# A change to a kernel

A Trainium2 kernel in raw Bass. Each change is traced through the code before it is run; then its result is given, and at the end why.

## The inputs

The reference program's inputs, by name, type and shape:

~~~text
x: float32 [64, 32, 512]
cond_128: float32 [64, 128]
fside_S_0: float32 [32]
L0_cond_W0: float32 [128, 128]
L0_cond_b0: float32 [128]
L0_cond_W1: float32 [128, 128]
L0_cond_b1: float32 [128]
L0_cond_W2: float32 [128, 8]
L0_cond_b2: float32 [8]
L0_cond_weight: float32 [8, 32, 32, 1]
L0_cond_bias_k: float32 [8, 32]
L0_attn_in_proj_w: float32 [10304, 512]
L0_attn_conv_weight: float32 [6144, 4]
L0_attn_conv_bias: float32 [6144]
L0_attn_dt_bias: float32 [64]
L0_attn_A_log: float32 [64]
L0_attn_D: float32 [64]
L0_attn_norm_weight: float32 [4096]
L0_attn_out_proj_w: float32 [512, 4096]
L0_cond2_weight: float32 [32, 8, 9]
L0_cond2_c_weight: float32 [32, 128]
L0_ffn_weight: float32 [512, 512]
L0_ffn_bias: float32 [512]
L0_ffn_centroids: float32 [64, 512]
L0_ffn_assignments: int32 [512]
~~~

## The kernel

This version passes the check below. Parts that the changes do not touch are left out, as marked.

~~~python
from contextlib import ExitStack
import concourse.bass as bass
from concourse import mybir
from concourse.alu_op_type import AluOpType as ALU
F32 = mybir.dt.float32
FR = mybir.dt.float32r
I32 = mybir.dt.int32
ACT = mybir.ActivationFunctionType
AX = mybir.AxisListType
NT = 16
NS = 32
XP = 520
RW = 3
RO = 2
# ... lines 15 to 27 stand in the diff
    def __init__(self, sem, events=(0,), step=1):
        self.sem = sem
        self.value = {event: step * (n + 1) for n, event in enumerate(events)}
# ... lines 31 to 34 left out
    def wait_ge(self, signal, event=0):
        value = signal.value[event]
        if self.passed.get(signal, 0) < value:
            self.engine.wait_ge(signal.sem, value)
            self.passed[signal] = value
def bc(a, *shape):
    return a.to_broadcast(list(shape))
def f(a):
    return a.bitcast(F32)
# ... lines 44 to 47 left out
def summed(n, i):
# ... lines 49 to 54 stand in the diff
                          w_ffn, b_ffn, asg, x2s, out):
    ctx = ExitStack()
    with ctx:
        def sb(name, shape, dt=F32):
            return ctx.enter_context(nc.sbuf_tensor(name, shape, dt))
        def signal(name, events=(0,), step=1):
            return Signal(ctx.enter_context(nc.semaphore("s_" + name)), events, step)
        acc = sb("acc", [128, NT, XP])
        xh = sb("xh", [128, 4, 1024], FR)
        xl = sb("xl", [128, 4, 1024], FR)
        wh = sb("wh", [128, 10, 512], FR)
        wl = sb("wl", [128, 10, 512], FR)
# ... lines 67 to 85 left out
        Lt = sb("Lt", [128, 1024])
# ... lines 87 to 89 left out
        yq = sb("yq", [128, 512])
        yg = sb("yg", [128, 512])
        ysum = sb("ysum", [128, 256])
        vr = sb("vr", [128, 4])
        rs = sb("rs", [128, 4])
        mh = sb("mh", [128, 2])
        C = sb("C", [128, C_END])
        P = sb("P", [128, P_END])
        AW = sb("AW", [128, NT, 32])
        bd2 = sb("bd", [128, 3, 128])
        abh2 = sb("ab", [64, 3, 128], FR)
# ... lines 101 to 107 stand in the diff
        avh = yh[:, :, :].rearrange("p b t -> p (b t)")
        avl = yl[:, :, :].rearrange("p b t -> p (b t)")
        xs = big[:, 0:2048].rearrange("p (j t) -> p j t", j=4)
# ... lines 111 to 116 left out
        yss = big[:, 7168:7680].rearrange("p (i t) -> p i t", i=4)
        pmx = gmt[:, 2, :]
        ident = C[:, C_ID:C_ID + 128]
# ... lines 120 to 122 left out
        W0, W1, eT, W2 = gin_t[:, 0:128], gin_t[:, 128:256], gin_t[:, 256:320], gin_t[:, 320:328]
        h1, h2 = yg[:, 0:64], yg[:, 64:128]
        b2t, bkt, attT = sm[:, 0:8], pb[0:8, 0:32], pb[0:8, 64:128]
        lg, eb, att, nm1, sm1, rc1 = sm[:, 8:16], sm[:, 16:24], sm[:, 24:32], sm[:, 32:33], sm[:, 33:34], sm[:, 34:35]
# ... lines 127 to 133 stand in the diff
        fh = xhf[:, 0:2304].rearrange("p (k c) -> p k c", k=4)
        fl = xlf[:, 0:2304].rearrange("p (k c) -> p k c", k=4)
        rwf = rw[:, :, :].rearrange("p a b -> p (a b)")
# ... lines 137 to 149 stand in the diff
            if T < LATE + 4:
# ... lines 151 to 163 stand in the diff
        turns = [(n, m) for n in range(NS) for m in range(10)]
        conved = [(n, m) for n in range(NS) for m in range(6)]
        groups = [(n, g[-1]) for n in range(NS) for g in sums(n)]
        blocks = range(4)
# ... lines 168 to 179 stand in the diff
        mlp, mlp_act = signal("mlp", range(3)), signal("mlpa", range(2))
# ... lines 181 to 184 left out
        cx_pe, cx_ok, w4_ok = signal("cx"), signal("cxm", range(3)), signal("w4")
# ... lines 186 to 196 left out
        proj_ok, evac_ok = signal("proj", turns), signal("ev", turns)
        tap, silu_ok = signal("tap", [(n, m, i) for n, m in conved for i in range(3)]), signal("silu", conved)
        xsd_ok = signal("xsd", tiles)
        av_hi, av_lo = signal("avh", range(NS)), signal("avl", range(NS))
        seg_ok, L_ok = signal("seg", [(n, r) for n in range(NS) for r in range(2)]), signal("L", [(n, r) for n in range(NS) for r in range(2)])
        T_ok = signal("T", [(n, i) for n in range(NS) for i in (1, 3)])
        G_ok, G_masked = signal("G", range(NS)), signal("Gm", range(NS))
        dtx_ok, M_ok, Y_ok = signal("dtx", tiles), signal("M", tiles), signal("Y", tiles)
        y_ok, yg_ok, yq_ok = signal("y", tiles), signal("yg", tiles), signal("yq", tiles)
        y_hi, y_lo, ys1, ys2 = signal("yh", tiles), signal("yl", tiles), signal("ys1", tiles), signal("ys2", tiles)
        S_ok, var_ok, rs_ok = signal("S", groups), signal("var", groups), signal("rs", groups)
# ... lines 208 to 214 stand in the diff
        dense_ok = signal("dn", [(T, c) for T in range(LATE) for c in (0, 1)] + [(T, 1) for T in range(LATE, NT)]
                          + [(T, 0) for T in range(LATE, NT)])
        top, top_neg, f_exp, f_rec = signal("fm", range(NT)), signal("fn", range(NT)), signal("se", range(NT)), signal("frc", range(NT))
        q_ok, res_ok = signal("q", range(NT)), signal("res", range(LATE))
        late_bias, late_dense, late_sum = (signal(k, range(LATE, NT)) for k in ("bq", "dq", "base"))
        pmx_turn, cols_ok, rsel_ok, rsel2_ok, rows_ok = signal("pt"), signal("cs", range(2)), signal("rsel"), signal("rsel2"), signal("rows")
        apart_sel, apart_add = signal("sel2", range(APART)), signal("add", range(APART))
        order_out = (4, 5, 0, 6, 10, 7, 1, 11, 8, 12, 2, 9, 13, 14, 3, 15)
        chosen, stored = signal("fin", [T for T in order_out if T >= APART]), signal("st", order_out, 16)
        def sync_program(e):
            sp = Once(e)
            e.dma_start(gin_t, gin).then_inc(ld_g.sem, 16)
            e.dma_start(P[:, :], prm).then_inc(ld_p.sem, 16)
            e.dma_start(C[:, :], cst).then_inc(ld_c.sem, 16)
            e.dma_start(b2t, b2).then_inc(ld_b2.sem, 16)
# ... lines 230 to 243 stand in the diff
                sp.wait_ge(w_hi, divmod(q - RW, 10))
                e.dma_start(rw[:, q % RW, :], w_in[10 * (u % 8) + m]).then_inc(ld_w[q % RW].sem, 16)
            def load_o(u, j):
                q = 4 * u + j
                if q >= RO:
                    sp.wait_ge(o_lo, divmod(q - RO, 4))
                    sp.wait_ge(o_hi, divmod(q - RO, 4))
                e.dma_start(ro[:, q % RO, :], w_out[4 * (u % 8) + j]).then_inc(ld_o[q % RO].sem, 16)
            def store_x2(T):
                sp.wait_ge(acc_ok, last_acc(T))
                sp.wait_ge(pad, 1)
# ... lines 255 to 270 stand in the diff
                for j in range(4):
# ... lines 272 to 275 left out
                if u == 8:
                    for T in range(8):
                        store_x2(T)
            sp.wait_ge(w_lo, (15, 9))
            for k in (0, 1):
# ... lines 281 to 301 stand in the diff
            sp.wait_ge(stored, order_out[-1])
        def tensor_program(e):
            pe = Once(e)
            def keep_busy(times):
                pe.wait_ge(ones)
                for _ in range(times):
                    e.matmul(PS[:, PP[0], :], yh[:, 0, 0:128], yh[:, 0, :], start=True, stop=True)
            def mix_tile(T, n):
                bd, bank = bd2[:, T % 3, :], X_bank(T)
# ... lines 311 to 323 left out
                if n >= 1:
                    pe.wait_ge(dtx_ok, (n - 1, 3))
                for b, first in ((abh2, True), (abl2, False)):
# ... lines 327 to 333 stand in the diff
                a = 512 * (b % 2)
# ... lines 335 to 339 left out
                else:
                    pe.wait_ge(dtx_ok, ({1: 0, 2: 15, 3: 16}[b], 1))
                i = 0
                for k in range(4):
                    for w, v in ((wdh, xh), (wdh, xl), (wdl, xh)):
                        mm = e.matmul(PS[0:64, PT, :], w[:, 64 * k:64 * k + 64], v[:, k, a:a + 512], start=(i == 0), stop=(i == 11))
                        i += 1
                mm.then_inc(D_ok.sem, 1)
            def dt_turn(b, n):
# ... lines 349 to 353 left out
                for i, src in enumerate((dr[:, 0:128], dr[:, 128:256], da[:, 0:128], da[:, 128:256])):
                    mm = e.transpose(PS[:, SEG[0], 128 * i:128 * i + 128], src, ident)
# ... lines 356 to 416 left out
            def G_all(n):
# ... lines 418 to 422 left out
                for i in range(4):
                    for q in range(4):
                        a = 128 * i + 32 * q
                        mm = e.matmul(PS[32 * q:32 * q + 32, PG, 32 * i:32 * i + 32], Bs[:, a:a + 32], Cs[:, a:a + 32],
                                      start=True, stop=True)
                mm.then_inc(G_ok.sem, 1)
            def Y(n, i):
# ... lines 430 to 441 left out
                for h in range(8):
                    for q in range(2):
                        c, p, a = 64 * (h % 2), slice(64 * q, 64 * q + 64), 256 * r + 64 * (h // 2)
                        mm = e.matmul(PS[c:c + 64, PY[q], a:a + 64], dtx[p, r, 64 * h:64 * h + 64], Mb[p, r, h], start=True, stop=True)
                mm.then_inc(Y_ok.sem, 1)
            def S(n, group):
                pe.wait_ge(ys2, (n, group[-1]))
                if group[0] == 0:
                    if n:
# ... lines 451 to 462 stand in the diff
                pe.wait_ge(y_hi, (n, i))
                pe.wait_ge(y_lo, (n, i))
                pe.wait_ge(o_lo, (u, 3))
                if i == 0:
# ... lines 467 to 476 stand in the diff
                        mm = e.matmul(PS[:, O_bank(n, i), :], v[:, r, 128 * j:128 * j + 128], w[:, j, :], start=(q == 0), stop=(q == 11))
                        q += 1
                mm.then_inc(O_ok.sem, 1)
# ... lines 480 to 486 stand in the diff
                    proj(n, m)
# ... lines 488 to 511 left out
                    if m == 9:
# ... lines 513 to 547 stand in the diff
                pe.wait_ge(f_lo01, 1)
# ... lines 549 to 562 stand in the diff
                        mm = e.matmul(PS[:, ffn_bank(T, c), 0:288], x3_slot(v, T)[:, 128 * k:128 * k + 128],
                                      w[:, k, 288 * c:288 * c + 288], start=(q == 0), stop=(q == 11))
                        q += 1
                mm.then_inc(ff_ok.sem, 1)
            keep_busy(4)
            pe.wait_ge(ld_g)
            e.matmul(PS[:, PT, 0:64], W0, eT, start=True, stop=True).then_inc(mlp.sem, 1)
# ... lines 570 to 578 left out
            e.matmul(PS[:, PY[0], 0:128], C[0:64, C_R:C_R + 128], cb[0:64, 1, 0:128], start=True, stop=True).then_inc(mix.sem, 1)
            e.transpose(PS[0:8, PY[1], 0:64], att, C[0:64, C_ID:C_ID + 64]).then_inc(mix.sem, 1)
            keep_busy(1)
            pe.wait_ge(mix_out, 1)
            e.matmul(PS[0:64, PG, 64:96], attT, bkt, start=True, stop=True).then_inc(mix.sem, 1)
# ... lines 584 to 586 left out
            keep_busy(4)
# ... lines 588 to 609 stand in the diff
                if step - 2 < LATE:
                    ffn(step - 2, 0)
            ffn(LATE, 0)
            pe.wait_ge(pmx_ok, NT - 1)
            pe.wait_ge(x3_lo, NT - 1)
            e.transpose(PS[0:64, PT, 0:128], pmx, ident).then_inc(pmx_turn.sem, 1)
            pe.wait_ge(cols_ok, 1)
            pe.wait_ge(hot)
            e.matmul(PS[:, PG, :], csel, ohf, start=True, stop=True).then_inc(rsel_ok.sem, 1)
# ... lines 619 to 621 left out
        def scalar_program(e):
# ... lines 623 to 639 left out
            def dt_first(b):
                bias = P[0:64, P_DTB:P_DTB + 1]
# ... lines 642 to 722 left out
            def stage(n):
                b = BLOCK_AT.get(n)
                for m in range(10):
# ... lines 726 to 757 left out
                        mixed_hi(4 * b + m - 2)
# ... lines 759 to 777 stand in the diff
                if T >= 2:
                    act.wait_ge(pmx_ok, T - 2)
                e.activation(PS[:, FB[r][1], 288:352], PS[:, FB[r][1], 224:288], ACT.Exp, bias=s4[:, 2 + r:3 + r], scale=10.0,
# ... lines 781 to 803 left out
            x3_biased(0)
            x3_biased(1)
# ... lines 806 to 822 stand in the diff
            e.copy(rows, PS[:, PT, :]).then_inc(rows_ok.sem, 1)
        def vector_program(e):
            dve = Once(e)
            def mixing_weights(T, c):
                n = c - T
                attp = PS[:, PY[0], 0:128].rearrange("p (t k) -> p t k", t=16)
# ... lines 829 to 833 left out
            def mix_operands(T):
# ... lines 835 to 843 left out
                for b, src, done in ((abh2, agbh, ab_hi), (abl2, agbl, ab_lo)):
                    e.tensor_tensor(b[:, T % 3, :].rearrange("p (b o) -> p b o", b=4),
                                    bc(f(src).rearrange("p (u o) -> p u o", u=1), 64, 4, 32),
                                    bc(C[0:64, C_ID + 4 * T:C_ID + 4 * T + 4].rearrange("p (b o) -> p b o", o=1), 64, 4, 32),
                                    ALU.mult).then_inc(done.sem, 1)
            def mixed_lo(T):
                a = 128 * (T % 8)
                src = PS[:, X_bank(T), :].rearrange("p (k t) -> p k t", k=4)
                dve.wait_ge(x_hi, T)
                e.tensor_tensor(xl[:, :, a:a + 128], src, f(xh[:, :, a:a + 128]), ALU.subtract).then_inc(x_lo.sem, 1)
            def side_inputs():
# ... lines 855 to 866 stand in the diff
                    if k == 0:
                        dve.wait_ge(d_exp, b)
                        op = e.tensor_scalar(da[:, :], x_, 2.0, None, ALU.add)
# ... lines 870 to 944 left out
            def y_out(n, i):
# ... lines 946 to 958 left out
                dve.wait_ge(y_ok, (n, i))
                dve.wait_ge(evac_ok, (n, 9))
                if (n, i) >= (0, 2):
                    dve.wait_ge(y_lo, before(n, i))
                e.tensor_tensor(ygb[r].rearrange("p (j t) -> p j t", j=4), y[:, r, :].rearrange("p (j t) -> p j t", j=4),
                                gate[:, :, a:a + 128], ALU.mult).then_inc(yg_ok.sem, 1)
            def variance(n, group):
                a, b, last = group[0], group[-1] + 1, (n, group[-1])
# ... lines 967 to 973 stand in the diff
                dve.wait_ge(O_ok, (n, i))
                dve.wait_ge(rs_ok, (n, summed(n, i)))
# ... lines 976 to 983 stand in the diff
                for m in range(10):
# ... lines 985 to 1034 left out
                        split_o_lo(n // 2, m - 6)
                    if b is not None and 2 <= m <= 5:
# ... lines 1037 to 1043 stand in the diff
                if T == 0:
# ... lines 1045 to 1048 left out
                e.tensor_tensor(spots[T][:, a:b], PS[:, ffn_bank(T, c), 0:b - a], bB[:, a:b], ALU.add).then_inc(dense_ok.sem, 1)
            def ffn_rows(T):
# ... lines 1051 to 1068 left out
                dve.wait_ge(pmx_ok, T - 1)
                e.scalar_tensor_tensor(out=pmx, in0=exq, scalar=rc, in1=pmx, op0=ALU.mult, op1=ALU.max).then_inc(pmx_ok.sem, 1)
                e.tensor_scalar(qs[:, T:T + 1], rc, 0.01, None, ALU.is_gt).then_inc(q_ok.sem, 1)
                if T == NT - 1:
                    dense(T, 1)
                if T >= LATE:
                    return
                dve.wait_ge(q_ok, T)
# ... lines 1077 to 1083 stand in the diff
                if T >= LATE:
                    dve.wait_ge(ff_ok, (T, 0))
                    dve.wait_ge(late_sum, T)
                    e.scalar_tensor_tensor(out=d[:, 0:288], in0=PS[:, ffn_bank(T, 0), 0:288], scalar=qs[:, T:T + 1],
                                           in1=d[:, 0:288], op0=ALU.mult, op1=ALU.add).then_inc(dense_ok.sem, 1)
                    dve.wait_ge(rsel_ok)
                    dve.wait_ge(dense_ok, (T, 0))
                else:
# ... lines 1092 to 1104 stand in the diff
            dve.wait_ge(mlp, 2)
            dve.wait_ge(ld_b2)
            e.tensor_tensor(lg, PS[0:64, PT, 0:8], b2t, ALU.add).then_inc(soft.sem, 1)
            dve.wait_ge(soft, 0)
            e.tensor_reduce(nm1, lg, AX.X, ALU.max, negate=True).then_inc(soft.sem, 1)
# ... lines 1110 to 1140 left out
            e.tensor_scalar(scol[:, :], s4[:, 1:2], -1.0, None, ALU.mult).then_inc(rate_in.sem, 1)
# ... lines 1142 to 1147 left out
            decayed(END, 2)
# ... lines 1149 to 1155 stand in the diff
            for k in (2, 3):
                dve.wait_ge(f_hi, k)
                e.tensor_tensor(fl[:, k, :], raws[k], f(fh[:, k, :]), ALU.subtract).then_inc(f_lo23.sem, 1)
# ... lines 1159 to 1165 stand in the diff
            e.tensor_scalar(ohf, asf, C[0:64, C_IOTA:C_IOTA + 1], None, ALU.is_equal).then_inc(hot.sem, 1)
            e.memset(pmx, 0.0).then_inc(pmx_ok.sem, 1)
            for step in range(2, NT + 2):
                if step <= NT:
                    x3_low(step - 1)
                ffn_rows(step - 2)
            dve.wait_ge(pmx_turn)
            e.tensor_reduce(sm[:, 40:41], PS[0:64, PT, 0:128], AX.X, ALU.max).then_inc(cols_ok.sem, 1)
# ... lines 1174 to 1178 left out
        def gpsimd_program(e):
# ... lines 1180 to 1249 left out
            def late_base(T):
                d, row = spots[T], qs[:, T:T + 1]
                pool.wait_ge(q_ok, T)
                e.tensor_tensor(d[:, 0:288], bB[:, 0:288], bc(row, 128, 288), ALU.mult).then_inc(late_bias.sem, 1)
                pool.wait_ge(dense_ok, (T, 1))
                e.tensor_tensor(d[:, 288:512], d[:, 288:512], bc(row, 128, 224), ALU.mult).then_inc(late_dense.sem, 1)
# ... lines 1256 to 1262 stand in the diff
                pool.wait_ge(res_ok, T)
# ... lines 1264 to 1270 stand in the diff
            mixing_weights(1)
# ... lines 1272 to 1296 left out
def kernel(x, cond_128, fside_S_0, L0_cond_W0, L0_cond_b0, L0_cond_W1, L0_cond_b1, L0_cond_W2, L0_cond_b2,
           L0_cond_weight, L0_cond_bias_k, L0_attn_in_proj_w, L0_attn_conv_weight, L0_attn_conv_bias, L0_attn_dt_bias,
           L0_attn_A_log, L0_attn_D, L0_attn_norm_weight, L0_attn_out_proj_w, L0_cond2_weight, L0_cond2_c_weight,
           L0_ffn_weight, L0_ffn_bias, L0_ffn_centroids, L0_ffn_assignments):
    import numpy as np
    import concourse.bacc as bacc
# ... lines 1303 to 1314 stand in the diff
    for g in range(8):
# ... lines 1316 to 1322 stand in the diff
        cc += [4096 + 128 * g, 5120 + 128 * g] + [512 * g + 128 * j for j in range(4)]
    cwp = np.stack([cw[c:c + 128] for c in cc], axis=1).reshape(128, 192)
    cbp = np.stack([cb[c:c + 128] for c in cc], axis=1)
    Dp = np.repeat(A(L0_attn_D), 64).reshape(32, 128).T
# ... lines 1327 to 1333 stand in the diff
    same = seq[:, None] == seq[None, :]
    cst = np.zeros((128, C_END), np.float32)
    cst[:, C_ID:C_ID + 128] = np.eye(128)
# ... lines 1337 to 1344 stand in the diff
    cst[:, C_V:C_V + 32] = s[:, None] <= np.arange(32)[None, :]
    cst[:, C_B4:C_B4 + 4] = seq[:, None] == np.arange(4)[None, :]
# ... lines 1347 to 1358 stand in the diff
    maps, args = {}, []
    for name, a in arrays.items():
        a = np.ascontiguousarray(a)
        maps[f"in_{name}"] = a
        args.append(nc.dram_tensor(f"in_{name}", a.shape, mybir.dt.from_np(a.dtype), kind="ExternalInput").ap())
    o = nc.dram_tensor("out_x", (16, 128, 512), F32, kind="ExternalOutput").ap()
# ... lines 1365 to 1368 stand in the diff
~~~

## The check

Each version is built for the chip and then run in the instruction-level simulator with its race detector on. The run must end, and the outputs must be finite and agree with the reference within bounds. A version can fail by a data race, a semaphore race, a deadlock, NaN or inf, wrong values, a read of memory that it has not written, or a refusal by the build. The simulator fills memory that was never written with NaN and refuses most reads of bytes that still belong to an earlier tile. The race detector takes semaphore waits and drains, with what follows from them, as order. Queue order serves between TensorE's matmuls and transposes, except in the row-tile case below; on another engine it does not order a compute instruction's write after an earlier compute instruction's read, whatever the distance. It also counts as data races, when nothing orders them, two engines on one PSUM bank and 32-partition quadrant, reads included; two matmuls from different row tiles of one tiling mode into one bank and quadrant; and two Pool instructions in which different Q7 cores both read or both write the same 16 partitions, the cores being counted from each operand's start partition. A wait on an engine's compute instruction covers its earlier compute instructions. Most reads of SBUF or PSUM bytes last written under another tensor's name are refused, padding included.

## Change 1, to the kernel above

~~~diff
--- before.py
+++ after.py
@@ -15,13 +15,13 @@
 LATE, APART = 10, 4
 END = NS - 1
 C_ID, C_U, C_GM, C_WM, C_ONE, C_R, C_V, C_B4, C_T16, C_IOTA, C_END = 0, 128, 256, 384, 512, 640, 768, 800, 804, 820, 821
-P_CW, P_CB, P_D, P_NW, P_B0, P_B1, P_DTB, P_AL, P_FS, P_END = 0, 192, 240, 272, 304, 305, 306, 307, 308, 309
+P_CW, P_CB, P_D, P_NW, P_B0, P_B1, P_DTB, P_AL, P_FS, P_END = 0, 192, 240, 272, 304, 305, 306, 307, 308, 312
 ATANH = (0.3333333366025886, 0.19999853166420317, 0.14296178984803795, 0.10853288028800023, 0.11612164156967222)
 GELU_IN = 128 + 128 + 64 + 8
 PP, PT, PG, PY, PO = (0, 1, 2), 6, 3, (4, 5), (7, 7, 5, 4)
 SEG = (7, 4)
 TB = ((PO[2], PT), (PT, PO[0]))
-FB = ((SEG[0], PP[2]), PY)
+FB = ((SEG[0], PY[0]), (SEG[0], PY[1]))
 BLOCK_AT = {0: 1, 15: 2, 16: 3}
 TURNED = {0: 0, 1: 1, 16: 2, 17: 3}
 class Signal:
@@ -49,6 +49,8 @@
     return next(g[-1] for g in sums(n) if i in g)
 def before(n, i, back=2):
     return divmod(4 * n + i - back, 4)
+def phases(a):
+    return a.rearrange("p (f j) -> p f j", f=4)
 def last_acc(T):
     return 16 * (T // 8) + 14 + (T // 4) % 2, T % 4
 def adaln_attn_ffn_kernel(nc, x, emb, gin, b2, wbank, biask, w_in, w_dt, w_out, prm, cst, cw4, ctxw,
@@ -101,7 +103,7 @@
         sm = sb("sm", [64, 64])
         scol = sb("scol", [128, 1])
         w4 = sb("w4", [128, 3, 32])
-        cxb = sb("cxb", [128, NT])
+        cxb = sb("cxb", [128, 4, NT])
         s4 = sb("s4", [128, 8])
         qs = sb("qs", [128, NT])
         PS = ctx.enter_context(nc.psum_tensor("PS", [128, 8, 512], F32))
@@ -127,7 +129,7 @@
         attx = cb[0:64, 1, 0:128].rearrange("p (t k) -> p t k", t=16)
         attr = big[:, 4096:4224].rearrange("p (t k) -> p t k", t=16)
         wb = big[:, 4224:4480].rearrange("p (o k) -> p o k", o=32)
-        cxt = yq[:, 128:192].rearrange("p (t b) -> p t b", b=4)
+        cxt = yq[:, 0:256].rearrange("p (t b) -> p t b", b=4)
         dt_max, dt_x = pb[:, 0:256], pb[:, 256:512]
         xhf = xh[:, :, :].rearrange("p a b -> p (a b)")
         xlf = xl[:, :, :].rearrange("p a b -> p (a b)")
@@ -137,13 +139,15 @@
         rof = ro[:, :, :].rearrange("p a b -> p (a b)")
         raws = (rwf[:, 0:576], rwf[:, 576:1152], rof[:, 0:576], cb[:, :, :].rearrange("p a b -> p (a b)")[:, 0:576])
         bB = pb[:, :]
-        asi, asf, ohf = xs[0:64, 2, :].bitcast(I32), xs[0:64, 3, :], Lt[0:64, 0:512]
+        asi, asf, ohf = Lt[0:64, 512:1024].bitcast(I32), y[0:64, 1, :], Lt[0:64, 0:512]
         spots = [big[:, 2048 + 512 * T:2560 + 512 * T] for T in range(14)] + [dtx[:, 0, :], dtx[:, 1, :]]
         rows = y[:, 0, :]
         rsel = PS[:, PG, :]
+        def tokens(T):
+            return acc[:, T, :].rearrange("p (f c) -> p f c", f=4)[:, :, 1:129]
         def G_of(T):
-            w = (wh, wl)[(T % 4) // 2][:, :, :].rearrange("p a b -> p (a b)").bitcast(F32)
-            return w[:, 2080 * (T % 2):2080 * (T % 2) + 2080].rearrange("p (b c) -> p b c", b=4)
+            w = (wh, wl)[T // 4 % 2][:, :, :].rearrange("p a b -> p (a b)").bitcast(F32)
+            return w[:, XP * (T % 4):XP * (T % 4) + XP].rearrange("p (b c) -> p b c", b=4)
         def x3_slot(high, T):
             if T < LATE:
                 return (xhf if high else xlf)[:, 2304 + 512 * (T % 3):2816 + 512 * (T % 3)]
@@ -151,13 +155,15 @@
                 return (oh if high else ol)[:, T - LATE, :]
             return (yh if high else yl)[:, T - LATE - 4, :]
         def ffn_bank(T, c):
-            if c == 0 and T >= LATE + 2:
-                return (PP[0], PP[1], FB[0][1], FB[1][1])[T - LATE - 2]
+            if c == 0 and T > LATE:
+                return (PP[0], PP[1], PP[2], FB[0][1], FB[1][1])[T - LATE - 1]
             return FB[T % 2][c]
         def X_bank(T):
             return (PT, PO[0], PY[1], PP[2], PY[0], PO[0], PY[1], PY[0])[T] if T < 8 else PT
         def O_bank(n, i):
-            return PP[2] if (n, i) == (END, 1) else PO[i]
+            return (SEG[0], PT, PY[1], SEG[0])[i] if n == END else PO[i]
+        def S_bank(n):
+            return PY[0] if n == END else PG
         def proj_bank(n, m):
             return PP[(10 * n + m) % 3]
         tiles = [(n, i) for n in range(NS) for i in range(4)]
@@ -168,12 +174,12 @@
         ld_g, ld_p, ld_c, ld_b2 = (signal(k, step=16) for k in ("ld_g", "ld_p", "ld_c", "ld_b2"))
         ld_wb, ld_bk, ld_wd, ld_c4, ld_cx = (signal(k, step=16) for k in ("ld_wb", "ld_bk", "ld_wd", "ld_c4", "ld_cx"))
         ld_x0 = [signal(f"ld_x0{T}", step=16) for T in range(4)]
-        ld_x = [None] + [signal(f"ld_x{c}", step=16) for c in range(1, 4)]
+        ld_x = [None] + [signal(f"ld_x{c}", step=64) for c in range(1, 4)]
         ld_w = [signal(f"ld_w{r}", [divmod(q, 10) for q in range(r, 160, RW)], 16) for r in range(RW)]
         ld_o = [signal(f"ld_o{r}", [divmod(q, 4) for q in range(r, 64, RO)], 16) for r in range(RO)]
         ld_f = [signal(f"ld_f{k}", step=16) for k in range(4)]
         ld_bf, ld_as = signal("ld_bf", step=16), signal("ld_as", step=16)
-        ld_G = [signal(f"ld_G{r}", [(T, j) for T in range(r, NT, 4) for j in range(4)], 16) for r in range(4)]
+        ld_G = [signal(f"ld_G{c}", range(4 * c, 4 * c + 4), 16) for c in range(4)]
         x2_out = [signal(f"x2_out{c}", range(4 * c, 4 * c + 4), 16) for c in range(4)]
         half_neg, fill, ones, table = signal("mh"), signal("fill"), signal("ones"), signal("table")
         pad, uf_ok = signal("pad", range(2)), signal("uf", range(2))
@@ -208,7 +214,7 @@
         O_ok, acc_ok = signal("O", tiles), signal("acc", tiles)
         f_hi, f_lo01, f_lo23 = signal("fh", range(4)), signal("fl0", range(2)), signal("fl1", range(2))
         hot_in, hot, pmx_ok = signal("oh0"), signal("oh1"), signal("pm", range(-1, NT))
-        conv_ok, x3_ok, x3t = signal("cv", range(NT)), signal("x3", range(NT)), signal("xt", range(NT))
+        conv_ok, x3_ok, x3t = signal("cv", range(4)), signal("x3", [(T, g) for T in range(NT) for g in range(4)]), signal("xt", range(NT))
         x3_hi, x3_lo = signal("x3h", range(NT)), signal("x3l", range(NT))
         halves = [(T, c) for T in range(NT) for c in ((1, 0) if T < LATE else (1,))] + [(T, 0) for T in range(LATE, NT)]
         ff_ok = signal("ff", halves)
@@ -230,14 +236,15 @@
             e.dma_start(big[:, 4224:4480], wbank).then_inc(ld_wb.sem, 16)
             e.dma_start(bkt, biask).then_inc(ld_bk.sem, 16)
             for T in range(4):
-                e.dma_start(acc[:, T, 4:516], x[T]).then_inc(ld_x0[T].sem, 16)
+                e.dma_start(tokens(T), phases(x[T])).then_inc(ld_x0[T].sem, 16)
             for m in range(RW):
                 e.dma_start(rw[:, m, :], w_in[m]).then_inc(ld_w[m].sem, 16)
             e.dma_start(cb[:, 0, 0:256], w_dt).then_inc(ld_wd.sem, 16)
             e.dma_start(y[:, 1, 0:96], cw4).then_inc(ld_c4.sem, 16)
-            e.dma_start(yq[:, 0:128], ctxw).then_inc(ld_cx.sem, 16)
+            e.dma_start(Lt[:, 512:1024], ctxw).then_inc(ld_cx.sem, 16)
             for c in range(1, 4):
-                e.dma_start(acc[:, 4 * c:4 * c + 4, 4:516], x[4 * c:4 * c + 4].rearrange("t p d -> p t d")).then_inc(ld_x[c].sem, 16)
+                for T in range(4 * c, 4 * c + 4):
+                    e.dma_start(tokens(T), phases(x[T])).then_inc(ld_x[c].sem, 16)
             def load_w(u, m):
                 q = 10 * u + m
                 sp.wait_ge(w_lo, divmod(q - RW, 10))
@@ -255,16 +262,15 @@
                 e.dma_start(x2s[T], acc[:, T, :]).then_inc(x2_out[T // 4].sem, 16)
             def load_G(T):
                 sp.wait_ge(x2_out[T // 4], 4 * (T // 4) + 3)
-                if T < 4:
-                    sp.wait_ge(proj_ok, (END, 4 if T % 2 == 0 else 8))
-                else:
-                    sp.wait_ge(conv_ok, T - 4)
-                for j in range(4):
-                    src = bass.AP(x2s.tensor, T * 128 * XP + j, [[XP, 32], [32 * XP, 4], [1, 520 - j]])
-                    e.dma_start(G_of(T)[32 * j:32 * j + 32, :, 0:520 - j], src).then_inc(ld_G[T % 4].sem, 16)
+                if T < 8:
+                    sp.wait_ge(proj_ok, (END, 4))
+                else:
+                    sp.wait_ge(conv_ok, T // 4 - 2)
+                src = bass.AP(x2s.tensor, T * 128 * XP, [[XP // 4, 128], [32 * XP, 4], [1, XP // 4]])
+                e.dma_start(G_of(T), src).then_inc(ld_G[T // 4].sem, 16)
             def store(T, done):
                 sp.wait_ge(done, T)
-                e.dma_start(out[T], acc[:, T, 4:516]).then_inc(stored.sem, 16)
+                e.dma_start(phases(out[T]), tokens(T)).then_inc(stored.sem, 16)
             for m in range(RW, 10):
                 load_w(0, m)
             for u in range(16):
@@ -281,21 +287,20 @@
                 e.dma_start(raws[k], w_ffn[k]).then_inc(ld_f[k].sem, 16)
             sp.wait_ge(o_lo, (15, 3))
             e.dma_start(raws[2], w_ffn[2]).then_inc(ld_f[2].sem, 16)
-            for T in (0, 2, 1, 3):
+            for T in range(8):
                 load_G(T)
             sp.wait_ge(silu_ok, (END, 5))
             e.dma_start(raws[3], w_ffn[3]).then_inc(ld_f[3].sem, 16)
             e.dma_start(bB, b_ffn).then_inc(ld_bf.sem, 16)
-            sp.wait_ge(T_ok, (END, 3))
-            for j in range(4):
-                sp.wait_ge(xsd_ok, (END, j))
+            sp.wait_ge(M_ok, (END, 3))
             e.dma_start(asi, asg).then_inc(ld_as.sem, 16)
             for T in range(8, 12):
                 store_x2(T)
-            for T in range(4, NT):
-                if T == 9:
-                    for t in range(12, 16):
-                        store_x2(t)
+            for T in range(8, 12):
+                load_G(T)
+            for T in range(12, 16):
+                store_x2(T)
+            for T in range(12, 16):
                 load_G(T)
             for T in order_out:
                 store(T, apart_add if T < APART else chosen)
@@ -327,7 +332,7 @@
                     e.matmul(PS[:, bank, :].rearrange("p (k t) -> p k t", k=4), onr,
                              bc(b[:, T % 3, :].rearrange("p (k t) -> p k t", k=1), 64, 4, 128), start=first, stop=False)
                 for k in range(4):
-                    mm = e.matmul(PS[:, bank, 128 * k:128 * k + 128], acc[:, T, 4 + 128 * k:132 + 128 * k], bd,
+                    mm = e.matmul(PS[:, bank, 128 * k:128 * k + 128], tokens(T)[:, k], bd,
                                   start=False, stop=(k == 3))
                 mm.then_inc(X_ok.sem, 1)
             def dt_product(b):
@@ -451,12 +456,14 @@
                         pe.wait_ge(var_ok, (n - 1, 3))
                     else:
                         pe.wait_ge(cx_ok, 0)
+                    if n == END:
+                        pe.wait_ge(y_ok, (n, 3))
                 elif group == (1, 2):
                     pe.wait_ge(G_masked, n + 1)
                 else:
                     pe.wait_ge(var_ok, (n, group[0] - 1))
                 for i in group:
-                    mm = e.matmul(PS[:, PG, 256 + i:257 + i], yss[:, i, :], C[:, C_ONE:C_ONE + 1], start=True, stop=True)
+                    mm = e.matmul(PS[:, S_bank(n), 256 + i:257 + i], yss[:, i, :], C[:, C_ONE:C_ONE + 1], start=True, stop=True)
                 mm.then_inc(S_ok.sem, 1)
             def O(n, i):
                 r, u = i % 2, n // 2
@@ -467,10 +474,10 @@
                     pe.wait_ge(dtx_ok, (n, 3))
                 elif i == 1 and n < END:
                     pe.wait_ge(acc_ok, (n, 0))
-                elif i == 1:
-                    pe.wait_ge(evac_ok, (n, 7))
-                else:
+                elif i >= 2:
                     pe.wait_ge(y_ok, (n, 3))
+                if (n, i) == (END, 3):
+                    pe.wait_ge(acc_ok, (n, 0))
                 q = 0
                 for j in range(4):
                     for v, w in ((yh, oh), (yh, ol), (yl, oh)):
@@ -480,7 +487,9 @@
             def context():
                 pe.wait_ge(ld_cx)
                 pe.wait_ge(G_masked, 0)
-                e.matmul(PS[:, PG, 128:192], yq[:, 0:128], eT, start=True, stop=True).then_inc(cx_pe.sem, 1)
+                for g in range(4):
+                    mm = e.matmul(PS[:, PG, 256 + 64 * g:320 + 64 * g], Lt[:, 512 + 128 * g:640 + 128 * g], eT, start=True, stop=True)
+                mm.then_inc(cx_pe.sem, 1)
             def stage(n):
                 b = BLOCK_AT.get(n)
                 for m in range(10):
@@ -513,35 +522,33 @@
                         turn_x(n, 1)
                         Y(n, 0)
                         Y(n, 1)
-            def conv2(T):
-                pe.wait_ge(ld_G[T % 4], (T, 3))
-                if T >= 2:
-                    pe.wait_ge(x3_ok, T - 2)
-                else:
-                    pe.wait_ge(evac_ok, (END, 8 + T))
-                for q, off in enumerate((0, 4)):
-                    for b in range(4):
-                        e.matmul(PS[32 * b:32 * b + 32, PP[T % 2], :], w4[:, q, :], G_of(T)[:, b, off:off + 512],
-                                 start=(q == 0), stop=False)
-            def conv2_last_tap(T):
-                for b in range(4):
-                    for t in (T, T + 1):
-                        r = (b + t) % 4
-                        p = slice(32 * r, 32 * r + 32)
-                        mm = e.matmul(PS[32 * b:32 * b + 32, PP[t % 2], :], w4[p, 2, :], G_of(t)[p, b, 8 - r:520 - r],
-                                      start=False, stop=True)
-                        if b == 3:
-                            mm.then_inc(conv_ok.sem, 1)
+            def conv2(c):
+                if c:
+                    pe.wait_ge(x3_ok, (4 * c - 1, 3))
+                else:
+                    pe.wait_ge(evac_ok, (END, 9))
+                    pe.wait_ge(var_ok, (END - 1, 3))
+                    pe.wait_ge(G_masked, END)
+                    pe.wait_ge(w4_ok)
+                pe.wait_ge(ld_G[c], 4 * c + 3)
+                for t in range(4):
+                    for a in range(3):
+                        for k in range(4):
+                            for b in range(4):
+                                g = (b + k) % 4
+                                p = slice(32 * g, 32 * g + 32)
+                                mm = e.matmul(PS[32 * b:32 * b + 32, g, 128 * t:128 * t + 128], w4[p, a, :],
+                                              G_of(4 * c + t)[p, b, a:a + 128], start=(a == 0), stop=(a == 2))
+                mm.then_inc(conv_ok.sem, 1)
             def turn(T):
-                pe.wait_ge(x3_ok, T)
-                if T >= 2:
-                    pe.wait_ge(x3_lo, T - 2)
-                elif T == 0:
-                    pe.wait_ge(dtx_ok, (END, 3))
-                else:
-                    pe.wait_ge(var_ok, (END, 3))
-                for k in range(4):
-                    mm = e.transpose(PS[:, (PT, PG)[T % 2], 128 * k:128 * k + 128], xs[:, T % 2, 128 * k:128 * k + 128], ident)
+                pe.wait_ge(x3_ok, (T, 3))
+                if T:
+                    pe.wait_ge(x3_lo, T - 1)
+                else:
+                    pe.wait_ge(acc_ok, (END, 1))
+                turned = PS[:, PT, :].rearrange("p (f b g o) -> p g b f o", f=4, b=4, g=4)
+                for g in range(4):
+                    mm = e.transpose(turned[:, g], xs[:, T % 4, 128 * g:128 * g + 128], ident)
                 mm.then_inc(x3t.sem, 1)
             def ffn(T, c):
                 pe.wait_ge(x3_lo, T)
@@ -549,14 +556,15 @@
                 pe.wait_ge(f_lo23, 1)
                 if c == 0 and T >= LATE + 4:
                     pe.wait_ge(dense_ok, (T, 1))
-                elif c == 0 and T >= LATE + 2:
-                    pe.wait_ge(x3_ok, T + 2)
+                elif c == 0 and T > LATE:
+                    pe.wait_ge(x3_ok, (NT - 1, 3))
+                elif c == 0 and T:
+                    pe.wait_ge(dense_ok, (T - 1, 0))
                 elif T >= 2:
-                    pe.wait_ge(dense_ok, (T - 2, c))
-                    if c == 1:
-                        pe.wait_ge(pmx_ok, T - 2)
-                else:
-                    pe.wait_ge(acc_ok, (END, 1) if T == 0 else (END, 3))
+                    pe.wait_ge(dense_ok, (T - 2, 1))
+                    pe.wait_ge(pmx_ok, T - 2)
+                else:
+                    pe.wait_ge(acc_ok, (END, 3))
                 q = 0
                 for k in range(4):
                     for v, w in ((True, fh), (True, fl), (False, fh)):
@@ -588,22 +596,18 @@
             for n in range(NS):
                 stage(n)
             conv2(0)
-            conv2(1)
-            conv2_last_tap(0)
             O(END, 0)
             Y(END, 2)
             Y(END, 3)
             O(END, 1)
             S(END, (0, 1))
-            turn(0)
             O(END, 2)
             O(END, 3)
+            turn(0)
             S(END, (2, 3))
             for step in range(2, NT + 2):
-                if step < NT and step % 2 == 0:
-                    conv2(step)
-                    conv2(step + 1)
-                    conv2_last_tap(step)
+                if step + 2 < NT and step % 4 == 2:
+                    conv2((step + 2) // 4)
                 if step <= NT:
                     turn(step - 1)
                 ffn(step - 2, 1)
@@ -759,19 +763,22 @@
                     if m == 8:
                         expo(n)
             def x3_biased(T):
-                act.wait_ge(conv_ok, T)
-                if T >= 2:
-                    act.wait_ge(x3t, T - 2)
+                act.wait_ge(conv_ok, T // 4)
+                act.wait_ge(cx_ok, 2)
+                if T >= 4:
+                    act.wait_ge(x3t, T - 4)
                 else:
                     act.wait_ge(T_ok, (END, 3))
-                e.activation(xs[:, T % 2, :], PS[:, PP[T % 2], :], ACT.Identity, bias=cxb[:, T:T + 1]).then_inc(x3_ok.sem, 1)
+                for g in range(4):
+                    e.activation(xs[:, T % 4, 128 * g:128 * g + 128], PS[:, g, 128 * (T % 4):128 * (T % 4) + 128], ACT.Identity,
+                                 bias=cxb[:, g, T:T + 1]).then_inc(x3_ok.sem, 1)
             def x3_high(T):
                 act.wait_ge(x3t, T)
                 if T >= LATE:
                     act.wait_ge(O_ok, (END, 3))
                 elif T >= 3:
                     act.wait_ge(ff_ok, (T - 3, 0))
-                e.copy(x3_slot(True, T), PS[:, (PT, PG)[T % 2], :]).then_inc(x3_hi.sem, 1)
+                e.copy(x3_slot(True, T), PS[:, PT, :]).then_inc(x3_hi.sem, 1)
             def ffn_exp(T):
                 r = T % 2
                 act.wait_ge(top_neg, T)
@@ -806,17 +813,18 @@
             for i in (2, 3):
                 y_high(END, i)
                 y_square(END, i)
-            x3_high(0)
+            x3_biased(2)
+            x3_biased(3)
             for k in range(4):
                 act.wait_ge(ld_f[k])
                 act.wait_ge(proj_ok, (END, 9))
                 e.copy(fh[:, k, :], raws[k]).then_inc(f_hi.sem, 1)
+            x3_high(0)
             for step in range(2, NT + 2):
-                if step < NT and step % 2 == 0:
-                    x3_biased(step)
-                    x3_biased(step + 1)
                 if step <= NT:
                     x3_high(step - 1)
+                if step + 2 < NT:
+                    x3_biased(step + 2)
                 ffn_exp(step - 2)
             act.wait_ge(rsel2_ok)
             act.wait_ge(yg_ok, (END, 3))
@@ -855,12 +863,13 @@
                 dve.wait_ge(ld_c4)
                 e.tensor_tensor(w4[:, :, :].rearrange("p q o -> p (q o)"), y[:, 1, 0:96], C[:, C_WM:C_WM + 96], ALU.mult).then_inc(w4_ok.sem, 1)
                 dve.wait_ge(cx_pe)
-                e.tensor_tensor(cxt, PS[:, PG, 128:192].rearrange("p (t b) -> p t b", b=4),
-                                bc(C[:, C_B4:C_B4 + 4].rearrange("p (o b) -> p o b", o=1), 128, 16, 4), ALU.mult).then_inc(cx_ok.sem, 1)
+                e.tensor_tensor(cxt, PS[:, PG, 256:512].rearrange("p (t b) -> p t b", b=4),
+                                bc(C[:, C_B4:C_B4 + 4].rearrange("p (o b) -> p o b", o=1), 128, 64, 4), ALU.mult).then_inc(cx_ok.sem, 1)
                 dve.wait_ge(cx_ok, 0)
-                e.tensor_reduce(yq[:, 192:208], cxt, AX.X, ALU.add).then_inc(cx_ok.sem, 1)
+                e.tensor_reduce(yq[:, 256:320], cxt, AX.X, ALU.add).then_inc(cx_ok.sem, 1)
                 dve.wait_ge(cx_ok, 1)
-                e.tensor_scalar(cxb[:, :], yq[:, 192:208], P[:, P_FS:P_FS + 1], None, ALU.add).then_inc(cx_ok.sem, 1)
+                e.tensor_tensor(cxb[:, :, :], yq[:, 256:320].rearrange("p (g t) -> p g t", g=4),
+                                bc(P[:, P_FS:P_FS + 4].rearrange("p (g o) -> p g o", o=1), 128, 4, NT), ALU.add).then_inc(cx_ok.sem, 1)
             def dt_series(b, first, last):
                 d, x_ = dt_max, dt_x
                 for k in range(first, last):
@@ -967,7 +976,7 @@
                 dve.wait_ge(S_ok, last)
                 if n >= 1:
                     dve.wait_ge(rs_ok, (n - 1, summed(n - 1, group[-1])))
-                e.tensor_scalar(vr[:, a:b], PS[:, PG, 256 + a:256 + b], 1.0 / 512.0, 1e-5, ALU.mult, ALU.add).then_inc(var_ok.sem, 1)
+                e.tensor_scalar(vr[:, a:b], PS[:, S_bank(n), 256 + a:256 + b], 1.0 / 512.0, 1e-5, ALU.mult, ALU.add).then_inc(var_ok.sem, 1)
             def add_out(n, i):
                 half, g, tb = who(n)
                 T = 8 * half + 4 * tb + i
@@ -976,8 +985,8 @@
                 dve.wait_ge(X_ok, T)
                 if n >= 2 and g >= 1:
                     dve.wait_ge(acc_ok, (n - 2, i))
-                e.scalar_tensor_tensor(out=acc[:, T, 4:516], in0=PS[:, O_bank(n, i), :], scalar=rs[:, i:i + 1],
-                                       in1=acc[:, T, 4:516], op0=ALU.mult, op1=ALU.add).then_inc(acc_ok.sem, 1)
+                e.scalar_tensor_tensor(out=tokens(T), in0=phases(PS[:, O_bank(n, i), :]), scalar=rs[:, i:i + 1],
+                                       in1=tokens(T), op0=ALU.mult, op1=ALU.add).then_inc(acc_ok.sem, 1)
             def stage(n):
                 b = BLOCK_AT.get(n)
                 series = {0: (0, {1: (0, 2), 2: (2, 4), 3: (4, 7), 4: (7, 9), 5: (9, 12)})}.get(n)
@@ -1037,7 +1046,7 @@
                         mixed_lo(4 * b + m - 2)
             def x3_low(T):
                 dve.wait_ge(x3_hi, T)
-                e.tensor_tensor(x3_slot(False, T), PS[:, (PT, PG)[T % 2], :], f(x3_slot(True, T)), ALU.subtract).then_inc(x3_lo.sem, 1)
+                e.tensor_tensor(x3_slot(False, T), PS[:, PT, :], f(x3_slot(True, T)), ALU.subtract).then_inc(x3_lo.sem, 1)
             def dense(T, c):
                 a, b = ((0, 288), (288, 512))[c]
                 dve.wait_ge(ff_ok, (T, c))
@@ -1077,7 +1086,7 @@
                 if T < APART:
                     e.tensor_scalar(d, d, qs[:, T:T + 1], None, ALU.mult).then_inc(res_ok.sem, 1)
                 else:
-                    e.scalar_tensor_tensor(out=d, in0=d, scalar=qs[:, T:T + 1], in1=acc[:, T, 4:516],
+                    e.scalar_tensor_tensor(out=phases(d), in0=phases(d), scalar=qs[:, T:T + 1], in1=tokens(T),
                                            op0=ALU.mult, op1=ALU.add).then_inc(res_ok.sem, 1)
             def choose(T):
                 d = spots[T]
@@ -1092,13 +1101,13 @@
                     dve.wait_ge(rsel_ok)
                     dve.wait_ge(res_ok, T)
                 dve.wait_ge(x2_out[T // 4], 4 * (T // 4) + 3)
-                e.copy_predicated(acc[:, T, 4:516], rsel.bitcast(I32), d).then_inc(chosen.sem, 1)
+                e.copy_predicated(tokens(T), phases(rsel.bitcast(I32)), phases(d)).then_inc(chosen.sem, 1)
             e.memset(mh[:, :], -0.5).then_inc(half_neg.sem, 1)
             e.memset(Lt[:, 0:512], 1.0).then_inc(fill.sem, 1)
             dve.wait_ge(fill)
             e.tensor_copy(yh[:, 0, :], Lt[:, 0:512]).then_inc(ones.sem, 1)
-            e.memset(acc[:, :, 0:4], 0.0).then_inc(pad.sem, 1)
-            e.memset(acc[:, :, 516:520], 0.0).then_inc(pad.sem, 1)
+            for c in (0, 129):
+                e.memset(acc[:, :, :].rearrange("p t (f c) -> p t f c", f=4)[:, :, :, c], 0.0).then_inc(pad.sem, 1)
             dve.wait_ge(ld_c)
             e.tensor_copy(onr, C[0:64, C_ONE:C_ONE + 128]).then_inc(uf_ok.sem, 1)
             e.tensor_copy(uf[:, :], C[:, C_U:C_U + 128]).then_inc(uf_ok.sem, 1)
@@ -1149,7 +1158,6 @@
             decayed(END, 3)
             y_out(END, 2)
             y_out(END, 3)
-            x3_low(0)
             variance(END, (0, 1))
             add_out(END, 0)
             add_out(END, 1)
@@ -1159,7 +1167,9 @@
             variance(END, (2, 3))
             add_out(END, 2)
             add_out(END, 3)
+            x3_low(0)
             dve.wait_ge(ld_as)
+            dve.wait_ge(yq_ok, (END, 3))
             e.tensor_copy(asf, asi).then_inc(hot_in.sem, 1)
             dve.wait_ge(hot_in)
             dve.wait_ge(M_ok, (END, 3))
@@ -1256,7 +1266,7 @@
                 pool.wait_ge(late_bias, T)
                 pool.wait_ge(late_dense, T)
                 pool.wait_ge(acc_ok, last_acc(T))
-                e.tensor_tensor(d, d, acc[:, T, 4:516], ALU.add).then_inc(late_sum.sem, 1)
+                e.tensor_tensor(phases(d), phases(d), tokens(T), ALU.add).then_inc(late_sum.sem, 1)
             def finish_apart(T):
                 d = spots[T]
                 pool.wait_ge(rows_ok)
@@ -1264,7 +1274,7 @@
                 pool.wait_ge(x2_out[T // 4], 4 * (T // 4) + 3)
                 e.tensor_tensor(d, d, rows, ALU.mult).then_inc(apart_sel.sem, 1)
                 pool.wait_ge(apart_sel, T)
-                e.tensor_tensor(acc[:, T, 4:516], acc[:, T, 4:516], d, ALU.add).then_inc(apart_add.sem, 1)
+                e.tensor_tensor(tokens(T), tokens(T), phases(d), ALU.add).then_inc(apart_add.sem, 1)
             pool.wait_ge(bd_ok, 3)
             for T in range(4):
                 split_w_lo(0, T)
@@ -1303,12 +1313,13 @@
     from concourse.bass_utils import run_bass_kernel_spmd
     A = np.asarray
     cat = np.concatenate
-    xa = A(x).reshape(16, 128, 512)
+    by_phase = np.arange(512).reshape(128, 4).T.reshape(512)
+    xa = A(x)[:, :, by_phase].reshape(16, 128, 512)
     embT = A(cond_128).T
     gin = cat([A(L0_cond_W0), A(L0_cond_W1), embT, A(L0_cond_W2)], axis=1)
     b2 = np.tile(A(L0_cond_b2)[None, :], (64, 1))
     wbank = np.tile(A(L0_cond_weight)[..., 0].transpose(2, 1, 0).reshape(32, 256), (4, 1))
-    wi = A(L0_attn_in_proj_w)
+    wi = A(L0_attn_in_proj_w)[:, by_phase]
     def lay(rows):
         return wi[rows].T.reshape(4, 128, 128).transpose(1, 0, 2).reshape(128, 512)
     rows = []
@@ -1316,7 +1327,7 @@
         rows += [8192 + 128 * g, 9216 + 128 * g] + [4096 + 512 * g + 128 * j for j in range(4)] + [512 * g + 128 * j for j in range(4)]
     w_in = np.stack([lay(slice(r, r + 128)) for r in rows])
     w_dt = wi[10240:10304].T.reshape(4, 128, 64).transpose(1, 0, 2).reshape(128, 256)
-    w_out = A(L0_attn_out_proj_w).T.reshape(32, 128, 512)
+    w_out = A(L0_attn_out_proj_w)[by_phase].T.reshape(32, 128, 512)
     cw, cb = A(L0_attn_conv_weight), A(L0_attn_conv_bias)
     cc = []
     for g in range(8):
@@ -1327,7 +1338,7 @@
     nw = A(L0_attn_norm_weight).reshape(32, 128).T
     dtb = np.tile(A(L0_attn_dt_bias), 2)[:, None]
     alog = np.tile(A(L0_attn_A_log), 2)[:, None]
-    prm = cat([cwp, cbp, Dp, nw, A(L0_cond_b0)[:, None], A(L0_cond_b1)[:, None], dtb, alog, np.tile(A(fside_S_0), 4)[:, None]], axis=1)
+    prm = cat([cwp, cbp, Dp, nw, A(L0_cond_b0)[:, None], A(L0_cond_b1)[:, None], dtb, alog, np.tile(A(fside_S_0).reshape(4, 8).T, (16, 1))], axis=1)
     p = np.arange(128)
     s = p % 32
     seq = p // 32
@@ -1337,8 +1348,9 @@
     cst[:, C_U:C_U + 128] = same & (p[:, None] > p[None, :])
     t = np.arange(64)
     cst[:, C_GM:C_GM + 64] = (t[None, :] // 32 == seq[:, None] % 2) & (t[None, :] % 32 >= s[:, None])
-    m4 = (s[:, None] // 8) == (np.arange(32)[None, :] // 8)
-    cst[:, C_WM:C_WM + 96] = cat([m4, m4, m4], axis=1)
+    q = np.arange(96)
+    tap = 4 * (q // 32)[None, :] + (p % 4)[:, None] - (q % 32 // 8)[None, :]
+    cst[:, C_WM:C_WM + 96] = (tap >= 0) & (tap <= 8)
     cst[:, C_ONE:C_ONE + 128] = 1.0
     b = np.arange(64)
     cst[:64, C_R:C_R + 128] = (b[:, None] % 4) == seq[None, :]
@@ -1347,12 +1359,11 @@
     cst[:64, C_T16:C_T16 + 16] = (b[:, None] // 4) == np.arange(16)[None, :]
     cst[:, C_IOTA] = p
     w2 = A(L0_cond2_weight)
-    wt = np.tile(w2.transpose(1, 2, 0), (4, 1, 1))
-    cw4 = np.concatenate([np.stack([wt[:, j], wt[:, 4 + j], wt[:, 8]], axis=1) for j in range(4)]).reshape(128, 96)
-    ctxw = np.tile(A(L0_cond2_c_weight).T, (1, 4))
-    w_ffn = cat([A(L0_ffn_weight).T, A(L0_ffn_centroids).T], axis=1).reshape(4, 128, 576)
-    b_ffn = np.tile(cat([A(L0_ffn_bias), np.zeros(64, np.float32)])[None, :], (128, 1))
-    asg = np.tile(A(L0_ffn_assignments)[None, :], (64, 1))
+    cw4 = w2[(8 * seq[:, None] + (q % 8)[None, :]), (s // 4)[:, None], np.clip(tap, 0, 8)]
+    ctxw = cat([np.tile(A(L0_cond2_c_weight)[8 * g:8 * g + 8].T, (1, 16)) for g in range(4)], axis=1)
+    w_ffn = cat([A(L0_ffn_weight)[by_phase].T, A(L0_ffn_centroids).T], axis=1)[by_phase].reshape(4, 128, 576)
+    b_ffn = np.tile(cat([A(L0_ffn_bias)[by_phase], np.zeros(64, np.float32)])[None, :], (128, 1))
+    asg = np.tile(A(L0_ffn_assignments)[by_phase][None, :], (64, 1))
     arrays = dict(x=xa, emb=embT, gin=gin, b2=b2, wbank=wbank, biask=A(L0_cond_bias_k), w_in=w_in, w_dt=w_dt, w_out=w_out,
                   prm=prm, cst=cst, cw4=cw4, ctxw=ctxw, w_ffn=w_ffn, b_ffn=b_ffn, asg=asg)
     nc = bacc.Bacc("TRN2", target_bir_lowering=False, num_devices=1, dynamic_dma_scratch_size=1024)
@@ -1365,4 +1376,4 @@
     x2s = nc.dram_tensor("x2s", (16, 128, XP), F32, kind="Internal").ap()
     adaln_attn_ffn_kernel(nc, *args, x2s, o)
     r = run_bass_kernel_spmd(nc, [maps], core_ids=[0])
-    return r.results[0]["out_x"].reshape(64, 32, 512)
+    return r.results[0]["out_x"].reshape(64, 32, 4, 128).transpose(0, 1, 3, 2).reshape(64, 32, 512)
~~~

### Trace

1. Diff in order.
- Constants: `P_END` 312; `FB=((7,4),(7,5))`; helper `phases`; `cxb` [128,4,16].
- Views: `cxt` yq 0:256; `asi` Lt 512:1024; `asf` y slot 1; `tokens`; `G_of`.
- Banks: `ffn_bank`, `O_bank`, `S_bank`.
- Signals: `ld_x` step 64, `ld_G` per chunk, `conv_ok` 4 events, `x3_ok` 64 events.
- Sync: x loads, ctxw into Lt, `load_G`, asg wait, store order.
- Tensor: `mix_tile`, S, O, `context`, `conv2`, `turn`, `ffn`, tail order.
- Scalar: four biased copies per tile, `x3_high(0)` later.
- Vector: context bias, PT reads, `tokens` views, pads, `x3_low(0)` later, `asf` wait.
- Pool: `tokens` views. Host: phase permutation, new taps, output inverse.

2. Is the phase layout consistent? A row holds 4 phases of 130 columns, 4·130=520=XP, data at 1..128. Pads at c=0 and 129 are written by two memsets of [128,16,4], matching `pad` range(2). Column c of phase j is position 4(c-1)+j. `load_G` reads `[[130,128],[32*520,4],[1,130]]`: partition p=4s+j is channel s, phase j, since 4·130=520; the last partition ends at element 16640=32·520 of its block. In bounds.

3. Convolution taps. Tap a at output column m reads position 4(a+m-1)+j; output 4m+f needs tap 4a+j-f, and the host has `4 * (q // 32) + (p % 4) - (q % 32 // 8)`. Row tile g holds channels 8g..8g+7, and `cw4` takes output 8·seq+q%8, input s//4. The mask clears taps outside 0..8. Output partition is 32b+8f+o, and `cxb`, `ctxw` tiled by 8 and `fside.reshape(4,8).T` tiled 16 times agree in o. prm has 308+4=312 columns.

4. Are row tiles sharing a bank? `g = (b + k) % 4`, output bank g, partitions 32b. Each bank sees one row tile only. Per bank and quadrant the order is t=0: a=0 (start), 1, 2; then t=1. The PSUM page says a start clears bits, not data, over the whole bank and quadrant; the previous t group is finished, so nothing is lost. The last matmul increments `conv_ok`, and matmuls complete in order.

5. Who held banks 0..3 before `conv2(0)`? Projections: `evac_ok (END, 9)`. Bank 3: G by `G_masked, END`, S of stage 30 by `var_ok (END-1, 3)`; S of END moves to bank 4. Later chunks wait `x3_ok (4c-1, 3)`: chunk 1 at step 2 waits tile 3, chunk 2 at step 6 tile 7, chunk 3 at step 10 tile 11. Scalar issues `x3_biased(7)` at step 5; its needs include x3t(3) and conv 1, both issued. No cycle.

6. G buffers. Tiles 0..3 use elements 0..2079 of wh, tiles 4..7 of wl, so weight slots 0..4 only; `proj_ok (END, 4)` covers them. Tile 8 waits conv_ok 0, tile 12 conv_ok 1, the readers of wh and wl. `ld_G[c]` gets 4 DMAs of 16 and the wait is 64, the full total; `ld_x` likewise 64. Chunk 3 stores precede its loads, with `x2_out` at 64 waited.

7. END banks. O uses (7,6,5,7). O(END,0) waits `dtx_ok (n,3)`, which also frees bank 6 of the turned x for O(END,1), later on the queue. O(END,2) in 5 waits `y_ok (END,3)`. O(END,3) reuses 7 and waits `acc_ok (END,0)`. S in bank 4 waits `y_ok (END,3)`. Could that wait close a loop? Vector issues `y_out` 2 and 3 before `variance(END,(0,1))`, after Y(END,3) on the tensor queue; then add_out 0 follows. It does not.

8. `turn(0)` writes bank 6 after `acc_ok (END, 1)`, the read of O(END,1). `turn(T)` waits `x3_lo T-1`, which follows `x3_hi T-1`. Vector's `x3_low(0)` now comes after add_out(END,3), which needs O(END,3) and S(2,3); these do not need `x3_lo 0`. Vector's wait for `f_hi` 2,3 needs scalar past `x3_biased(3)`, which needs only conv 0 and T_ok. `x3_high(0)` comes after those copies. The chain runs forward.

9. Transpose output: columns (f b g o) = 128f+32b+8g+o. Input partitions are (b f o), and `turned[:, g]` walks b, f, o, so slot k=f holds tokens 32b+8g+o. That is the lhsT `128 * k` slice against w_ffn rows ordered by phase. The output is [128,4,4,8] beside a [128,128] operand, 128 elements each; three free dims are encodable. Acceptance of differing ranks is a builder matter that no printed line rejects.

10. ffn banks. c=1: 4 for even T, 5 for odd; c=0: 7 up to T=10, then 0,1,2,4,5. ffn(0,·) waits `acc_ok (END,3)`, covering bank 7 and, through the variance, bank 4. ffn(1,0) waits `dense_ok (0,0)`; ffn(10,0) waits (9,0). T=11..13 wait x3_ok (15,3). T=14 in bank 4 waits dense_ok (14,1), with pmx_ok 15 already awaited on that queue. The call of `dense(T, 0)` is left out, but `res_ok` for T<LATE needs it inside `ffn_rows(T)`, so the T-1 wait has a supplier before it.

11. xs has four slots. Tiles 0..3 wait T_ok (END,3); T≥4 wait x3t T-4. The removed `xsd_ok` waits guarded slots 2 and 3 against the old asg load and the `asf` copy behind it. `x3_biased(2)` now follows y_high(END,3) on the scalar queue, behind `y_out`; the lines naming the xsd reader are left out.

12. Lt 512:1024. ctxw is loaded at the start and read by `context()`; L later writes Lt. The call place and L's waits are left out. L needs dt, whose series runs in stages m=1..5, while context follows the first G, so order is plausible but not printed. asg lands after `M_ok (END,3)`. `asf` overwrites y slot 1 after `yq_ok (END,3)`, behind the gate product that read it; `hot_in` orders the compare.

13. Context PSUM: bank 3, 256..511, four start groups in disjoint columns, no accumulation. S(0) overlaps 256..259 but waits `cx_ok 0`, after the read. cxt 256 columns, reduce to 256:320, then [128,4,16]; shapes agree and each step waits for its predecessor.

14. Host: in_proj columns, out_proj rows, ffn rows and columns, bias, assignments and x all use `by_phase`; centroid columns stay unpermuted in index, with rows permuted. The return transposes (4,128) back. `copy_predicated` has three [128,4,128] operands. Growth is 204 bytes per partition; the total cannot be formed.

15. Weighing: nothing printed fails. The riskiest new access is conv2's write of bank 3, closed by `pe.wait_ge(var_ok, (END - 1, 3))` with `G_masked, END`. What remains is the unprinted Lt order, a possible race. A pass is forecast.

Verdict before the run: it passes the check (chance of passing: 76 in 100).

### Result

The version passed the check. It also gave the right result on a Trainium2 chip.

## Why change 1 passed

A near version failed with a semaphore race:

~~~text
SemaphoreRace: PE (I-11923) waits for semaphore $127 s_ld_G0 >= 16, which can be met by SP (I-763) (incremented it to 16) and also by SP (I-768) (incremented it to 32): on hardware the wait may pass after either.
~~~

From that version to this one:

~~~diff
--- before.py
+++ after.py
@@ -180,5 +180,5 @@
         ld_f = [signal(f"ld_f{k}", step=16) for k in range(4)]
         ld_bf, ld_as = signal("ld_bf", step=16), signal("ld_as", step=16)
-        ld_G = [signal(f"ld_G{r}", range(r, NT, 4), 16) for r in range(4)]
+        ld_G = [signal(f"ld_G{c}", range(4 * c, 4 * c + 4), 16) for c in range(4)]
         x2_out = [signal(f"x2_out{c}", range(4 * c, 4 * c + 4), 16) for c in range(4)]
         half_neg, fill, ones, table = signal("mh"), signal("fill"), signal("ones"), signal("table")
@@ -268,5 +268,5 @@
                     sp.wait_ge(conv_ok, T // 4 - 2)
                 src = bass.AP(x2s.tensor, T * 128 * XP, [[XP // 4, 128], [32 * XP, 4], [1, XP // 4]])
-                e.dma_start(G_of(T), src).then_inc(ld_G[T % 4].sem, 16)
+                e.dma_start(G_of(T), src).then_inc(ld_G[T // 4].sem, 16)
             def store(T, done):
                 sp.wait_ge(done, T)
@@ -531,8 +531,7 @@
                     pe.wait_ge(G_masked, END)
                     pe.wait_ge(w4_ok)
+                pe.wait_ge(ld_G[c], 4 * c + 3)
                 for t in range(4):
-                    pe.wait_ge(ld_G[t], 4 * c + t)
-                for a in range(3):
-                    for t in range(4):
+                    for a in range(3):
                         for k in range(4):
                             for b in range(4):
~~~

The weakest place is the load count in front of `conv2`. `load_G` runs for tiles 0 to 7 with no wait on a convolution, so eight loads can be in flight. In the near version `ld_G{r}` served tiles r, r+4, r+8 and r+12. The wait for tile 0 was `s_ld_G0` >= 16, which the message says SP I-763 (to 16) or I-768 (to 32) could meet; likely the loads of tiles 0 and 4. The message gives the rule, and the DMA page agrees: two DMAs in flight on one semaphore can fill each other's count.

Here `ld_G[T // 4].sem` holds one chunk, and `pe.wait_ge(ld_G[c], 4 * c + 3)` asks for 4·16 = 64, which needs every increment. Tiles 4 to 7 count on `ld_G[1]`.

The same edit turns the loops. With `a` outside `t`, the four `t` groups of one bank and quadrant were open together. By the PSUM page each `start=(a == 0)` clears that bank's bits, so the next tap would overwrite t = 0 to 2 and lose their first tap. The near version stopped at the race, so this was not run. Now `for t` encloses `for a`, and each group ends before the next start.

The trace in hindsight. The forecast was right. Step 6 decided it: four DMAs of 16 and a wait for 64, one semaphore per chunk; step 4 closed the start order.

Step 8 is false where it says of `x3_biased(3)` that it "needs only conv 0 and T_ok": `x3_biased` also has `act.wait_ge(cx_ok, 2)`, which vector posts early. The conclusion stands.

Step 10 on `pmx_ok` before tile 14, step 11 on the `xs` reader and step 12 on `Lt` rested on left-out lines. The pass settles the `Lt` order and step 9's operand ranks for the checker; the chip run gave right results.

To carry over. When loads are regrouped or issued further ahead, check for each semaphore that every wait needs all increments that may be in flight, except those ordered after the wait or after the increments it counts; when several start groups share a bank and quadrant, check that each ends before the next start.
